# A change to a kernel

A Trainium2 kernel in raw Bass. Each change is traced through the code before it is run; then its result is given, and at the end why.

## The inputs

From the reference program:

~~~python
kernel_name = 'mk_gnn_preln_d2_gnn_r64_707eb5'
~~~

The reference program's inputs, by name, type and shape:

~~~text
x: float32 [100000, 32]
src: int32 [50000]
dst: int32 [50000]
edge_attr_2: float32 [50000, 2]
L0_gnn_weight: float32 [9, 32, 32]
L0_gnn_root_w: float32 [32, 32]
L0_gnn_root_b: float32 [32]
L1_gnn_W_gat: float32 [32, 256]
L1_gnn_att_src: float32 [8, 32]
L1_gnn_att_dst: float32 [8, 32]
L1_gnn_bias_gat: float32 [32]
L1_gnn_w1: float32 [32, 128]
L1_gnn_b1: float32 [128]
L1_gnn_w2: float32 [128, 32]
L1_gnn_b2: float32 [32]
L1_gnn_g1: float32 [32]
L1_gnn_be1: float32 [32]
L1_gnn_g2: float32 [32]
L1_gnn_be2: float32 [32]
~~~

## The kernel

This version passes the check below. Parts that the changes do not touch are left out, as marked.

~~~python
import concourse.bass as bass
from concourse import mybir
from concourse.alu_op_type import AluOpType as ALU
from contextlib import ExitStack
F32 = mybir.dt.float32
I32 = mybir.dt.int32
ACT = mybir.ActivationFunctionType
AX = mybir.AxisListType
N, E, F, H, HID, KS = 100000, 50000, 32, 8, 128, 9
P = 125
TN = N // P
NB, NJ, CE = 5, 5, 16
SE = NJ * CE
TE = NB * SE
NC = NB * NJ
CN = TN // NC
W = CE * F
G = CE // 4
GF = 4 * F
WT = G * P
# ... lines 21 to 27 stand in the diff
CREDIT = 4
class Uses:
    def __init__(self, depth=1):
        self.depth, self.base, self.n = depth, 0, 0
    def next(self):
        self.at = self.base + self.n
        self.room = self.at + CREDIT - min(self.n, self.depth - 1)
# ... lines 35 to 37 left out
    def loop(self, b, per):
        self.first = self.base + self.n
        self.base, self.n = self.first + b * per, 0
    def end(self, times, per):
        assert self.n == per, (self.n, per)
        self.base, self.n = self.first + times * per, 0
# ... lines 44 to 48 left out
def waves(name, before):
    out = []
    for w in range(NJ if name else 2):
        wave = {}
        for part, lag in (("n3", 2), ("n2", 1), ("n1", 0), ("e2", 1), ("e1", 0)):
# ... lines 54 to 57 left out
        out.append(wave)
# ... lines 59 to 63 left out
def gnn_program(nc, x, src, dst, edge_attr, w0, root_w, root_b, w_gat, att_src, att_dst, bias_gat,
# ... lines 65 to 73 left out
    edge_slots = lambda a: a.rearrange("(b p s) -> p b s", b=NB, p=P)
    with ExitStack() as ctx:
        sb = lambda name, shape, dt=F32: ctx.enter_context(nc.sbuf_tensor(name, shape, dt))
        ps = lambda name: ctx.enter_context(nc.psum_tensor(name, [128, 512], F32))
        sem = lambda name: ctx.enter_context(nc.semaphore(name))
# ... lines 79 to 86 left out
        basis = region2[:, 0:TE * KS]
        products = region2[:, TE * KS:TE * KS + 2 * KS * GF]
        w0_bd = region2[:, 5904:5904 + KS * GF]
        attr = region1[:, 0:800]
        hats = region1[:, 800:3200]
        row_f = region1[0:33, 3200:3200 + 2 * NB * P]
        row_s = region1[0:1, 4500:4500 + 2 * NB * P]
        whole = region1[0:33, 5800:5800 + NB * P]
        row_i = region1[0:1, 6500:6500 + 2 * NB * P].bitcast(I32)
        dst_i = region1[:, 7800:7800 + TE].bitcast(I32)
        dst_f = region1[:, 8200:8200 + TE]
# ... lines 98 to 100 left out
        ring = sb("ring", [128, NJ, W])
# ... lines 102 to 104 left out
        xT = sb("xT", [128, 3, WT]); hT = sb("hT", [128, 5, WT])
        sq = sb("sq", [128, 4, W]); hrow = sb("hrow", [128, 4, W])
        var = sb("var", [128, 4, CE]); std = sb("std", [128, 4, CE]); rstd = sb("rstd", [128, 4, CE])
        hid = sb("hid", [128, 4, WT])
        stage = sb("stage", [128, W])
        ident = sb("ident", [128, 128]); ident_bias = sb("ident_bias", [128, 128]); center = sb("center", [128, GF])
        root_bd = sb("root_bd", [128, GF])
        gat_bd = sb("gat_bd", [128, H * GF])
        base_bd = sb("base_bd", [128, GF])
        att_vec = sb("att_vec", [128, 2 * H])
        att_bd = sb("att_bd", [128, 4, 2 * H]); src_bd = sb("src_bd", [128, 4, H])
        w1_q = sb("w1_q", [128, 4, HID]); w2_c = sb("w2_c", [128, F])
        cols = sb("cols", [128, 8])
        ones = sb("ones", [128, 128])
        bias_row = sb("bias_row", [128, 2, W])
        g2_b = sb("g2_b", [128, F]); be2_b = sb("be2_b", [128, F])
        cont = sb("cont", [128, TE]); cont_next = sb("cont_next", [128, TE])
        head = sb("head", [128, TE]); tail = sb("tail", [128, TE])
        degree = sb("degree", [128, TE])
        scatter_to = sb("scatter_to", [128, TE], I32)
        row_cont = sb("row_cont", [33, NB * P]); row_pass = sb("row_pass", [33, NB * P])
        row_pass_back = sb("row_pass_back", [33, NB * P])
        tails = sb("tails", [128, NB * (F + 1)]); tails_row = sb("tails_row", [33, 1 + P])
        carry_in = sb("carry_in", [33, P]); carry_row = sb("carry_row", [128, P]); carry_last = sb("carry_last", [33, 1])
        carry = sb("carry", [128, NB * (F + 1)])
        next_i = sb("next_i", [128, NB], I32)
        rows = hid[:, :, :].rearrange("p t w -> p (t w)")
        a_tails, a_in, a_carry = rows[0:F + 1, 0:1 + NB * P], rows[0:F + 1, 640:640 + NB * P], rows[0:F + 1, 1280:1280 + NB * P]
        flat = nodes[:, :, :].rearrange("p j w -> p (j w)")
        s_tails, s_in, s_carry = flat[0:H, 0:1 + NB * P], flat[0:H, 640:640 + NB * P], flat[0:H, 1280:1280 + NB * P]
        T = [ps(f"T{i}") for i in range(2)]
# ... lines 136 to 141 stand in the diff
        index_in = [sem(f"index_in{j}") for j in range(NJ)]
        ring_used = sem("ring_used")
        ring_saved = [sem(f"ring_saved{j}") for j in range(NJ)]
        ring_filled = sem("ring_filled")
        nodes_in = [sem(f"nodes_in{j}") for j in range(NJ)]
        nodes_ready = sem("nodes_ready")
        base_ready = sem("base_ready")
        rows_used = sem("rows_used")
        nodes_out = [sem(f"nodes_out{j}") for j in range(NJ)]
        spare_zero = sem("spare_zero")
        t_ready = sem("t_ready"); t_done = sem("t_done")
        c_ready = sem("c_ready"); c_done = sem("c_done")
        v_ready = sem("v_ready"); v_done = sem("v_done")
        f_ready = sem("f_ready"); f_done = sem("f_done")
        sq_ready = sem("sq_ready"); var_ready = sem("var_ready"); std_ready = sem("std_ready")
        dve_step = sem("dve_step")
        tails_ready = sem("tails_ready"); carry_ready = sem("carry_ready")
        exp_ready = sem("exp_ready")
        cleared = sem("cleared")
        exp_in = sem("exp_in")
        softmax_done = sem("softmax_done")
        sum_ready = sem("sum_ready")
        row_ready = sem("row_ready")
        stage_ready = sem("stage_ready"); msgs_done = sem("msgs_done")
        block = ctx.enter_context(nc.Block())
        unit = lambda t, k: t[0:P, k, :]
        BOOT = 0
# ... lines 169 to 177 stand in the diff
                rows = of.rearrange("(b p j s) -> b p j s", b=NB, p=P, j=NJ)
# ... lines 179 to 190 stand in the diff
                load(root_bd[q, q], root_w)
                load(gat[q, :], w_gat)
                load(w1_q[q, t, :], w1)
                load(cols[q, 1:2], g1.rearrange("(f a) -> f a", a=1))
                load(cols[q, 2:3], be1.rearrange("(f a) -> f a", a=1))
            load(cols[:, 0:1], b1.rearrange("(f a) -> f a", a=1))
            load(w2_c[:, :], w2)
            for k, v in enumerate((att_src, att_dst)):
                load(att[:, k, :], v.rearrange("(a h) f -> a (h f)", a=1).to_broadcast([128, H * F]))
            for k, v in enumerate((g2, be2)):
                load((g2_b, be2_b)[k][0:P, :], v.rearrange("(a f) -> a f", a=1).to_broadcast([P, F]))
            for k, v in enumerate((bias_gat, b2)):
# ... lines 203 to 214 stand in the diff
                if more:
                    index_load(src, b + 1, j, (b + 1) * DMAS)
                sp.dma_start(spare_rows[bass.ds(c, 1), :, :].rearrange("a p w -> (a p) w"), stage[0:P, :]).then_inc(spare_zero, 16)
                sp.wait_ge(nodes_ready, c + 1)
                for to in (x1_rows, x1_plain):
                    sp.dma_start(to[:, bass.ds(c * 2 * W, 2 * W)], nodes[0:P, j, :]).then_inc(nodes_out[j], 16)
                if more:
                    sp.wait_ge(nodes_out[j], (b + 1) * 32)
                    sp.dma_start(nodes[0:P, j, :], x_rows[:, bass.ds((c + NJ) * 2 * W, 2 * W)]).then_inc(nodes_in[j], 16)
            with sp.Fori(0, NB - 1) as b:
                for j in range(NJ):
                    a_chunk(b, j, True)
            for j in range(NJ):
                a_chunk(NB - 1, j, False)
            for j in range(NJ):
                sp.wait_ge(nodes_out[j], NB * 32)
            def node_load(u, i):
                sp.dma_start(nodes[0:P, i, 0:W], x1_plain[:, bass.ds(u * W, W)]).then_inc(nodes_in[i], 16)
            def node_store(u, i, ready):
                sp.wait_ge(nodes_ready, ready)
                sp.dma_start(out_rows[:, bass.ds(u * W, W)], nodes[0:P, i, 0:W]).then_inc(nodes_out[i], 16)
# ... lines 236 to 243 left out
            def unit_turn(name, b, i):
# ... lines 245 to 247 left out
                if following and i < UNITS[following]:
                    sp.wait_ge(nodes_out[i], stored[name][i] + (b + 1) * 16)
                    node_load(FIRST[name] + (b + 1) * n + i if following == name else FIRST[following] + i, i)
            def base_save(c, j):
                sp.wait_ge(base_ready, c + 1)
                sp.dma_start(base_dst[bass.ds(c, 1), :, :].rearrange("a p w -> (a p) w"), nodes[0:P, j, W:2 * W]).then_inc(ring_saved[j], 16)
            def wave_moves(name, b, w, wave):
                if name == "B":
                    more = not isinstance(b, int) or b < NB - 1
                    index_load(dst if more else src, b + 1 if more else 0, w, (2 * NB + b + 1) * DMAS)
                    sp.dma_start(x1_dst[bass.ds(b * NJ + w, 1), :, :].rearrange("a p w -> (a p) w"), ring[0:P, w, :]).then_inc(ring_saved[w], 16)
# ... lines 259 to 284 left out
            def e_load(c, j):
                sp.dma_start(nodes[0:P, j, 0:W], x1_dst[bass.ds(c, 1), :, :].rearrange("a p w -> (a p) w")).then_inc(nodes_in[j], 16)
                sp.dma_start(nodes[0:P, j, W:2 * W], base_dst[bass.ds(c, 1), :, :].rearrange("a p w -> (a p) w")).then_inc(nodes_in[j], 16)
            for j in range(NJ):
                sp.wait_ge(nodes_out[j], OUT_DONE[j])
                sp.wait_ge(ring_saved[j], NB * 32)
            sp.wait_ge(softmax_done, 1)
            for j in range(NJ):
                e_load(j, j)
            with sp.Fori(0, NB - 1) as b:
                for j in range(NJ):
                    sp.wait_ge(rows_used, b * NJ + j + 1)
                    e_load((b + 1) * NJ + j, j)
            for j in range(NJ):
                sp.wait_ge(ring_dma[j], 5 * NB * DMAS)
        @block.gpsimd
        def _(pool):
            pool.memset(ident[:, :], 0.0).then_inc(boot_pe, 1)
            pool.memset(w0_bd[:, :], 0.0).then_inc(boot_pool, 1)
            pool.memset(root_bd[:, :], 0.0).then_inc(boot_pool, 1)
            pool.memset(w1_q[:, :, :], 0.0).then_inc(boot_pool, 1)
            pool.wait_ge(boot_pe, 1)
# ... lines 307 to 311 left out
            pool.iota(scatter_to[:, :], pattern=[[P * SE, NB], [1, SE]], base=N, channel_multiplier=SE).then_inc(boot_pool, 1)
            def gather(table, rows, j):
                pool.sem_inc(cleared, 1)
                for s in range(CE):
                    pool.indirect_dma_start(
                        out=ring[0:P, j, s * F:(s + 1) * F], out_offset=None, in_=table[:, :],
                        in_offset=bass.IndirectOffsetOnAxis(ap=index[0:P, j, s:s + 1], axis=0)).then_inc(ring_dma[j], 16)
# ... lines 319 to 328 left out
            with pool.Fori(0, NB) as b:
                for j in range(NJ):
                    pool.wait_ge(ring_filled, b * NJ + j + 1)
                    pool.sem_inc(cleared, 1)
                    for s in range(CE):
                        pool.indirect_dma_start(
                            out=x1_table[:, :], out_offset=bass.IndirectOffsetOnAxis(ap=index_out[0:P, j, s:s + 1], axis=0),
                            in_=ring[0:P, j, s * F:(s + 1) * F], in_offset=None, compute_op=ALU.add).then_inc(ring_dma[j], 16)
            for j in range(NJ):
                pool.wait_ge(ring_dma[j], 2 * NB * DMAS)
# ... lines 339 to 357 left out
            with pool.Fori(0, NB) as b:
                for j in range(NJ):
                    pool.wait_ge(ring_filled, NC + b * NJ + j + 1)
                    pool.sem_inc(cleared, 1)
                    for s in range(CE):
                        pool.indirect_dma_start(
                            out=out[:, :], out_offset=bass.IndirectOffsetOnAxis(ap=index_out[0:P, j, s:s + 1], axis=0),
                            in_=ring[0:P, j, s * F:(s + 1) * F], in_offset=None,
                            bounds_check=last_row, oob_is_err=False).then_inc(ring_dma[j], 16)
        @block.tensor
        def _(pe):
# ... lines 369 to 371 left out
            def transpose(rows, then=None):
                at, bank = tq.next()
                pe.wait_ge(t_done, tq.room)
                for g in range(G):
                    i = nc.tensor.transpose(T[bank][:, g * P:(g + 1) * P], rows[:, g * GF:(g + 1) * GF], ident[0:P, 0:P])
                    i.then_inc(t_ready, 1) if g == G - 1 else None
                return at
            def product(cols_T, right, n=GF, bias=None, t_at=None, frees=None):
                at, bank = cq.next()
                pe.wait_ge(c_done, cq.room)
                if t_at is not None:
                    pe.wait_ge(t_done, t_at + 1 + CREDIT)
                if bias is not None:
                    mm(C[bank][0:P, :], ones[:, 0:P], bias_row[:, bias, :], start=True, stop=True, skip_group_check=True)
                for g in range(G):
                    i = mm(C[bank][0:P, g * n:(g + 1) * n], cols_T[:, g * P:(g + 1) * P], right,
                           start=bias is None, stop=True, skip_group_check=True)
                    if g == 0 and frees is not None:
                        i.then_inc(frees, 1)
# ... lines 391 to 403 stand in the diff
                for t in quarters:
                    at, bank = fq.next()
                    pe.wait_ge(f_done, fq.room)
                    mm(V[4 - fq.depth + bank][:, 0:WT], w1_q[:, t, :], nT, start=True, stop=True).then_inc(f_ready, 1)
            def back(nT):
                at, bank = cq.next()
                pe.wait_ge(c_done, cq.room)
                mm(C[bank][0:P, :], ones[:, 0:P], bias_row[:, 1, :], start=True, stop=True, skip_group_check=True)
                for g in range(G):
                    mm(C[bank][0:P, g * GF:(g + 1) * GF], nT[:, g * P:(g + 1) * P], center[:, :], start=False, stop=True, skip_group_check=True)
# ... lines 414 to 419 left out
            def to_T(cols_T, right, t_at, bias=None, plus=None):
# ... lines 421 to 423 left out
                if plus is not None:
                    mm(T[bank][0:P, :], ident_bias[0:P + 1, 0:P], plus, start=True, stop=True, skip_group_check=True)
                else:
                    mm(T[bank][0:P, :], ones[:, 0:P], bias_row[:, bias, :], start=True, stop=True, skip_group_check=True)
                for g in range(G):
                    i = mm(T[bank][0:P, g * GF:(g + 1) * GF], cols_T[:, g * P:(g + 1) * P], right, start=False, stop=True, skip_group_check=True)
                i.then_inc(t_ready, 1)
            def values(j, g, pieces):
                for q in pieces:
                    at, bank = vq.next()
                    pe.wait_ge(v_done, vq.room)
                    mm(V[bank][0:P, 0:3 * GF], hT[:, HE[j], g * P:(g + 1) * P], w0_bd[:, q * 3 * GF:(q + 1) * 3 * GF],
                       start=True, stop=True).then_inc(v_ready, 1)
            st_t, st = {}, {}
            def a_wave(jx, jh, jv, b):
# ... lines 439 to 443 left out
                def center_rows(k):
                    if jx is not None:
                        if k == 0:
                            pe.wait_ge(ring_dma[jx], (b + 1) * DMAS)
# ... lines 448 to 496 left out
            def joins(m, n, tail_cols, carries_in):
                for half in (0, 1):
                    pe.wait_ge((tails_ready, carry_ready)[half], m + 1)
                    for bb in range(NB):
                        at, bank = tq.next()
                        pe.wait_ge(t_done, tq.room)
                        if half == 0:
                            nc.tensor.transpose(T[bank][0:n, 0:P], tail_cols[0:P, bb * n:(bb + 1) * n], ident[0:P, 0:P]).then_inc(t_ready, 1)
                        else:
                            nc.tensor.transpose(T[bank][0:P, 0:n], carries_in[:, bb * P:(bb + 1) * P], ident[0:n, 0:n]).then_inc(t_ready, 1)
            tq.restart()
            joins(0, F + 1, tails, a_carry)
            def wave_products(wave, loaded, gathered):
                t = {}
                if "n3" in wave:
                    pe.wait_ge(c_done, st["n2"] + 1 + CREDIT)
                    t["n3"] = transpose(unit(hrow, 2))
                if "n2" in wave:
                    pe.wait_ge(c_done, st["n1"] + 1 + CREDIT)
                    t["n2"] = transpose(unit(hrow, 1))
                if "n3" in wave:
                    pe.wait_ge(t_done, t["n3"] + 1 + CREDIT)
                    hidden(xT[:, 2, :])
                if "n2" in wave:
                    st["n2"] = product(hT[:, 1, :], base_bd[:, :], bias=0, t_at=t["n2"])
                if "n1" in wave:
                    pe.wait_ge(nodes_in[wave["n1"][1]], loaded(wave["n1"]))
                    t["n1"] = transpose(nodes[0:P, wave["n1"][1], 0:W])
                if "e2" in wave:
                    pe.wait_ge(c_done, st["e1"] + 1 + CREDIT)
# ... lines 527 to 532 stand in the diff
                    to_T(hT[:, 0, :], base_bd[:, :], bias=0, t_at=t["e2"])
                    product(hT[:, 0, :], att_bd[:, :, :].rearrange("f t h -> f (t h)"), n=8 * H)
# ... lines 535 to 542 stand in the diff
            def wave_block(name, before, b):
                for wave in waves(name, before):
                    wave_products(wave, lambda unit_of: loads[unit_of[1]] + (b + 1) * 16,
                                  ({"B": 2, "D": 3}.get(name, 0) * NB + b + 1) * DMAS)
            before = None
            for name in "CBD":
                per = PER[name]
# ... lines 550 to 583 left out
            def e_block(x_block, y_block):
# ... lines 585 to 607 left out
                if x:
# ... lines 609 to 611 left out
                    nc.tensor.transpose(T[bank][:, 0:P], tails[0:P, 0:128], ident[0:P, 0:P]).then_inc(t_ready, 1)
                if y:
                    back(xT[:, 2, :])
                if x:
# ... lines 616 to 618 left out
                    nc.tensor.transpose(T[bank][0:P, 0:128], carry_row[:, :], ident[:, :]).then_inc(t_ready, 1)
# ... lines 620 to 627 left out
        def _(act):
# ... lines 629 to 631 left out
            act.wait_ge(boot_dve, 4)
            def evac(to, rows=128, width=WT, func=ACT.Copy, **kw):
                at, bank = tq.next()
                act.wait_ge(t_ready, at + 1)
                nc.scalar.activation(to, T[bank][0:rows, 0:width], func, **kw).then_inc(t_done, 1)
            def square(k, rows=None):
# ... lines 638 to 641 left out
                nc.scalar.activation(unit(sq, k), rows, ACT.Square).then_inc(sq_ready, 1)
            def root(k):
                at, _ = nq.next()
                act.wait_ge(var_ready, at + 1)
                nc.scalar.activation(unit(std, k), unit(var, k), ACT.Sqrt, scale=1.0 / F, bias=cols[0:P, 3:4]).then_inc(std_ready, 1)
            def hidden(quarters=range(4)):
                for t in quarters:
                    at, bank = fq.next()
                    act.wait_ge(f_ready, at + 1)
                    nc.scalar.activation(hid[:, t, :], V[4 - fq.depth + bank][:, 0:WT], ACT.Relu, bias=cols[:, 0:1]).then_inc(f_done, 1)
            def affine():
                evac(xT[:, 2, :], func=ACT.Identity, scale=cols[:, 1:2], bias=cols[:, 2:3])
            def a_wave(jx, jh):
                x, h = jx is not None, jh is not None
                if h: evac(hT[:, HE[jh], :]); evac(hT[:, 1, :]); root(2)
                if x: evac(xT[:, 0, :]); square(0)
                if h: evac(nodes[0:P, jh, 0:W], rows=P, width=W); evac(hT[:, 2, :])
                if x: root(0); evac(xT[:, 1, :]); square(1)
                if h:
                    evac(nodes[0:P, jh, W:2 * W], rows=P, width=W)
                    act.wait_ge(t_done, tq.at + 1 + CREDIT)
                    act.sem_inc(nodes_ready, 1)
                if x: root(1); evac(xT[:, 2, :]); square(2)
            def a_block(first, last=False):
                for w in range(2 if last else NJ):
                    a_wave(None if last else w, None if first and w == 0 or last and w == 1 else (w - 1) % NJ)
# ... lines 668 to 671 left out
                a_block(False)
                tq.end(NB - 1, 8 * NJ); cq.end(NB - 1, 3 * NJ); nq.end(NB - 1, 3 * NJ)
            a_block(False, True)
            def joins(n, to_rows):
                for bb in range(NB):
                    evac(to_rows[:, 1 + bb * P:1 + (bb + 1) * P], rows=n, width=P)
                for bb in range(NB):
# ... lines 679 to 688 stand in the diff
                    if "n1" in wave: evac(xT[:, 1, :])
# ... lines 690 to 695 stand in the diff
                            evac(nodes[0:P, wave["e2"][1], W:2 * W], rows=P, width=W)
# ... lines 697 to 704 stand in the diff
                per = PER[name]
                tq.restart(); cq.restart(); fq.restart()
                wave_block(name, before)
                with act.Fori(0, NB - 1) as b:
                    tq.loop(b, per["t"]); cq.loop(b, per["c"]); fq.loop(b, per["f"]); nq.loop(b, per["n"])
                    wave_block(name, name)
                    tq.end(NB - 1, per["t"]); cq.end(NB - 1, per["c"]); fq.end(NB - 1, per["f"]); nq.end(NB - 1, per["n"])
# ... lines 712 to 723 left out
            def e_block(x_block, y_block):
                x, y = x_block is not None, y_block is not None
                if x:
                    x_stage(x_block * NJ)
                    evac(hT[:, DIFF_T[0], :])
                for j in range(NJ):
# ... lines 730 to 732 left out
                    if y:
                        act.wait_ge(sum_ready, y_block * NJ + j + 1)
                        square(2, unit(hrow, 1))
                    if y2: hidden((0, 1))
                    if y2 and j > 1: root(3)
                    if y: root(2)
                    if y2: hidden((2, 3))
                    if more: evac(hT[:, DIFF_T[j + 1], :])
                    if y2: square(3)
                if y: affine(); hidden(); root(3)
                if x: evac(tails_row[0:F, 1:1 + P], rows=F, width=P)
                if y: square(3)
                if x: evac(carry[0:P, 0:F], rows=P, width=F)
                if y: root(3)
# ... lines 747 to 754 left out
        def _(dve):
            v = nc.vector
            steps = Uses()
            R = NB * P
            tq, cq, vq, nq, rq = Uses(2), Uses(2), Uses(4), Uses(), Uses(2)
            slots = lambda a: a.rearrange("p (s f) -> p s f", f=F)
            wide = lambda a: a.unsqueeze(2).to_broadcast([P, CE, F])
            def step(i):
                at, _ = steps.next()
                i.then_inc(dve_step, 1)
                dve.wait_ge(dve_step, at + 1)
# ... lines 766 to 786 stand in the diff
                step(v.tensor_tensor(tmp, gat[:, :], att[:, k, :], ALU.mult))
                step(v.tensor_reduce(att_vec[:, k * H:(k + 1) * H], heads(tmp), AX.X, ALU.add))
            for t in range(4):
                q = slice(t * F, (t + 1) * F)
                v.tensor_copy(att_bd[q, t, :], att_vec[q, :])
                v.tensor_copy(src_bd[q, t, :], att_vec[q, 0:H])
            mean = hrow[:, 1, 0:H]
            step(v.tensor_reduce(mean, heads(gat[:, :]), AX.X, ALU.add))
            step(v.tensor_scalar(mean, mean, 1.0 / F, None, ALU.mult))
            step(v.tensor_tensor(heads(tmp), heads(gat[:, :]), mean.unsqueeze(2).to_broadcast([128, H, F]), ALU.subtract))
            for t in range(4):
                q = slice(t * F, (t + 1) * F)
                i = v.tensor_scalar(gat_bd[q, :].rearrange("p (h t o) -> p h t o", h=H, t=4)[:, :, t, :], heads(hrow[q, 0, 0:H * F]),
                                    1.0 / H, None, ALU.mult)
            step(i)
            step(v.tensor_reduce(base_bd[:, :], gat_bd[:, :].rearrange("p (h c) -> p c h", h=H), AX.X, ALU.add))
            v.tensor_tensor(base_bd[:, :], base_bd[:, :], center[:, :], ALU.add)
            m1 = hrow[:, 2, 0:1]
            step(v.tensor_reduce(m1, w2_c[:, :], AX.X, ALU.add))
            step(v.tensor_scalar(m1, m1, 1.0 / F, None, ALU.mult))
            v.tensor_tensor(w2_c[:, :], w2_c[:, :], m1.to_broadcast([128, F]), ALU.subtract)
            for k in range(2):
                m2 = hrow[0:1, 2, 1 + k:2 + k]
                step(v.tensor_reduce(m2, bias_row[0:1, k, 0:F], AX.X, ALU.add))
                step(v.tensor_scalar(m2, m2, 1.0 / F, None, ALU.mult))
                step(v.tensor_tensor(bias_row[0:1, k, 0:F], bias_row[0:1, k, 0:F], m2.to_broadcast([1, F]), ALU.subtract))
# ... lines 813 to 860 stand in the diff
                dve.wait_ge(sq_ready, at + 1)
                v.tensor_reduce(unit(var, k), slots(unit(sq, k)), AX.X, ALU.add).then_inc(var_ready, 1)
                return at
            def scale_of(k, at):
                dve.wait_ge(std_ready, at + 1)
                step(v.reciprocal(unit(rstd, k), unit(std, k)))
# ... lines 867 to 870 left out
            def relu_rows(k, at):
                _, rows = bank_ready()
                scale_of(k, at)
                v.scalar_tensor_tensor(out=slots(unit(hrow, k)), in0=slots(rows), scalar=0.0, in1=wide(unit(rstd, k)),
                                       op0=ALU.max, op1=ALU.mult).then_inc(c_done, 1)
            def rows_over_std(k, at):
                at_c, rows = bank_ready()
                scale_of(k, at)
                v.tensor_tensor(slots(unit(hrow, k)), slots(rows), wide(unit(rstd, k)), ALU.mult).then_inc(c_done, 1)
                return at_c
            def scan_block(rows, b):
                here = bass.ds(b * SE, SE)
                feature = rows[0:P, :].rearrange("p (t f) -> p t f", f=F)
                dve.wait_ge(msgs_done, rq.at + 1 + CREDIT)
                for f in range(F):
                    i = v.tensor_tensor_scan(feature[:, here, f], cont[0:P, here], feature[:, here, f], 0.0, ALU.mult, ALU.add)
                step(i)
                return feature
            def join_rows(tails_in, joined_in, out_rows_, n, op, forward=True):
# ... lines 890 to 892 left out
                if forward:
                    step(v.tensor_tensor(joined_in, tails_in[:, 0:R], row_cont[0:n, :], ALU.mult))
                    v.tensor_tensor_scan(out_rows_, row_pass[0:n, :], joined_in, 0.0, ALU.mult, op).then_inc(carry_ready, 1)
                else:
                    v.memset(joined_in[:, R - 1:R], 0.0)
                    step(v.tensor_tensor(joined_in[:, 0:R - 1], tails_in[:, 2:R + 1], row_cont[0:n, 1:R], ALU.mult))
                    v.tensor_tensor_scan(out_rows_[:, ::-1], row_pass_back[0:n, ::-1], joined_in[:, ::-1], 0.0, ALU.mult, op).then_inc(carry_ready, 1)
# ... lines 900 to 902 left out
            def a_wave(x, cv):
                pending = []
                def products_of(g):
                    rq.next()
                    dve.wait_ge(msgs_done, rq.room)
                    for q in range(3):
                        at, bank = vq.next()
                        dve.wait_ge(v_ready, at + 1)
                        to = (g % 2) * KS * GF + q * 3 * GF
                        v.tensor_tensor(products[0:P, to:to + 3 * GF].rearrange("p (k o) -> p k o", o=F),
                                        V[bank][0:P, 0:3 * GF].rearrange("p (k o) -> p k o", o=F),
                                        basis[0:P, bass.ds((cv * G + g) * 4 * KS + q * 12, 12)].unsqueeze(2).to_broadcast([P, 12, F]),
                                        ALU.mult).then_inc(v_done, 1)
                    pending.append((g, at))
                def sum_of():
                    g, at = pending.pop(0)
                    dve.wait_ge(v_done, at + 1 + CREDIT)
                    v.tensor_reduce(msgs[0:P, bass.ds(cv * W + g * GF, GF)],
                                    products[0:P, (g % 2) * KS * GF:(g % 2 + 1) * KS * GF].rearrange("p (k c) -> p c k", k=KS),
                                    AX.X, ALU.add).then_inc(msgs_done, 1)
# ... lines 923 to 934 left out
            def a_block(b, first, last=False):
                for w in range(2 if last else NJ):
                    a_wave(not last, None if first and w < 2 else b * NJ + w - 2)
                    if w == 1 and not first:
# ... lines 939 to 949 left out
            v.tensor_copy(tails[0:P, :].rearrange("p (b f) -> p b f", f=F + 1)[:, :, 0:F],
                          msgs[0:P, :].rearrange("p (b s f) -> p b s f", b=NB, f=F)[:, :, SE - 1, :])
            step(v.tensor_tensor_scan(degree[0:P, :], cont[0:P, :], ones[0:P, 0:1].to_broadcast([P, TE]), 0.0, ALU.mult, ALU.add))
            v.memset(a_tails[:, 0:1], 0.0)
            v.tensor_copy(tails[0:P, :].rearrange("p (b f) -> p b f", f=F + 1)[:, :, F], by_block(degree)[:, :, SE - 1]).then_inc(tails_ready, 1)
            tq.base += 8 * NC
            join_rows(a_tails, a_in, a_carry, F + 1, ALU.add)
            masked_degree = hrow[0:P, 0, 0:TE]
            step(v.tensor_tensor(masked_degree.rearrange("p (b s) -> p b s", b=NB), by_block(head),
                                 block_carry[:, :, F:F + 1].to_broadcast([P, NB, SE]), ALU.mult))
            step(v.tensor_tensor(degree[0:P, :], degree[0:P, :], masked_degree, ALU.add))
# ... lines 961 to 968 stand in the diff
            heads_of = lambda a: a[0:P, :].rearrange("p (h t) -> p h t", h=H)
            def logits_dst(c):
                now = bass.ds(c * CE, CE)
                v.tensor_copy(diff[0:P, bass.ds(c * W, W)], unit(hrow, 0))
                _, rows = bank_ready()
                logits = rows[:, 0:2 * H * CE].rearrange("p (s h) -> p h s", h=2 * H)
                step(v.tensor_copy(heads_of(beta)[:, :, now], logits[:, H:2 * H, :]))
                own = heads_of(self_logit)[:, :, now]
                v.tensor_tensor(own, logits[:, 0:H, :], heads_of(beta)[:, :, now], ALU.add).then_inc(c_done, 1)
                dve.wait_ge(c_done, cq.at + 1 + CREDIT)
                step(v.scalar_tensor_tensor(out=own, in0=own, scalar=SLOPE, in1=own, op0=ALU.mult, op1=ALU.max))
            def logits_src(c):
                now = bass.ds(c * CE, CE)
                v.tensor_tensor(diff[0:P, bass.ds(c * W, W)], unit(hrow, 0), diff[0:P, bass.ds(c * W, W)], ALU.subtract)
                _, rows = bank_ready()
                bt = heads_of(beta)[:, :, now]
                v.tensor_tensor(bt, rows[:, 0:H * CE].rearrange("p (s h) -> p h s", h=H), bt, ALU.add).then_inc(c_done, 1)
                dve.wait_ge(c_done, cq.at + 1 + CREDIT)
                step(v.scalar_tensor_tensor(out=bt, in0=bt, scalar=SLOPE, in1=bt, op0=ALU.mult, op1=ALU.max))
                step(v.tensor_tensor(bt, bt, heads_of(self_logit)[:, :, now], ALU.subtract))
            st = {}
            def wave_rows(name, b, w, wave):
                if name == "C":
                    c = b * NJ + w
                    dve.wait_ge(ring_dma[w], NB * DMAS + b * DMAS)
                    to = ring[0:P, w, :]
                    step(v.tensor_tensor(slots(to), carry[0:P, bass.ds(b * (F + 1), F)].unsqueeze(1).to_broadcast([P, CE, F]),
                                         wide(head[0:P, bass.ds(c * CE, CE)]), ALU.mult))
                    step(v.tensor_tensor(to, to, msgs[0:P, bass.ds(c * W, W)], ALU.add))
                    v.tensor_tensor(slots(to), slots(to), wide(degree[0:P, bass.ds(c * CE, CE)]), ALU.mult)
                    v.tensor_copy(index_out[0:P, w, :], scatter_to[0:P, bass.ds(c * CE, CE)]).then_inc(ring_filled, 1)
# ... lines 1000 to 1074 left out
            def x_products(c, g, pending):
                rq.next()
                dve.wait_ge(msgs_done, rq.room)
                for q in range(2):
                    at, bank = vq.next()
                    dve.wait_ge(v_ready, at + 1)
                    to = (g % 2) * H * GF + q * 512
                    v.tensor_tensor(weighted[0:P, to:to + 512].rearrange("p (h t o) -> p h t o", h=4, t=4),
                                    VE[bank][0:P, :].rearrange("p (h t o) -> p h t o", h=4, t=4),
                                    heads_of(beta)[:, 4 * q:4 * q + 4, bass.ds(c * CE + 4 * g, 4)].unsqueeze(3).to_broadcast([P, 4, 4, F]),
                                    ALU.mult).then_inc(v_done, 1)
                pending.append((g, at))
            def x_sum(c, pending):
                g, at = pending.pop(0)
                dve.wait_ge(v_done, at + 1 + CREDIT)
                v.tensor_reduce(diff[0:P, bass.ds(c * W + g * GF, GF)],
                                weighted[0:P, (g % 2) * H * GF:(g % 2 + 1) * H * GF].rearrange("p (h c) -> p c h", h=H),
                                AX.X, ALU.add).then_inc(msgs_done, 1)
            def e_block(x_block, y_block):
                x, y = x_block is not None, y_block is not None
                pending, spreads = [], {}
                def y_sum(j):
# ... lines 1097 to 1103 left out
                    v.tensor_tensor(unit(hrow, 1), unit(hrow, 1), nodes[0:P, j, W:2 * W], ALU.add).then_inc(sum_ready, 1)
                def y_norm(j):
                    scale_of(2, spreads["sum"])
                    v.tensor_tensor(slots(unit(hrow, NORMED[j % 2])), slots(unit(hrow, 1)), wide(unit(rstd, 2)), ALU.mult).then_inc(row_ready, 1)
                def y_finish(j):
                    dve.wait_ge(ring_dma[j], (4 * NB + y_block) * DMAS)
# ... lines 1110 to 1127 left out
                if x:
                    feature = scan_block(diff, x_block)
                    v.tensor_copy(tails[0:P, 0:F].rearrange("p (a f) -> p a f", a=1),
                                  feature[:, bass.ds(x_block * SE + SE - 1, 1), :]).then_inc(tails_ready, 1)
                if y:
                    y_finish(NJ - 2)
                if x:
# ... lines 1135 to 1138 left out
                    v.tensor_tensor_scan(carry_row[0:F, :], row_pass[0:F, bass.ds(x_block * P, P)], carry_in[0:F, :], carry_last[0:F, 0:1],
                                         ALU.mult, ALU.add).then_inc(carry_ready, 1)
# ... lines 1141 to 1160 left out
def kernel(**inputs):
# ... lines 1162 to 1166 left out
    for name in _INS:
        a = np.ascontiguousarray(inputs[name])
        arrays[f"in_{name}"] = a
        args.append(nc.dram_tensor(f"in_{name}", a.shape, mybir.dt.from_np(a.dtype), kind="ExternalInput").ap())
# ... lines 1171 to 1174 left out
~~~

## The check

Each version is built for the chip and then run in the instruction-level simulator with its race detector on. The run must end, and the outputs must be finite and agree with the reference within bounds. A version can fail by a data race, a semaphore race, a deadlock, NaN or inf, wrong values, a read of memory that it has not written, or a refusal by the build. The simulator fills memory that was never written with NaN and refuses most reads of bytes that still belong to an earlier tile. The race detector takes semaphore waits and drains, with what follows from them, as order. Queue order serves between TensorE's matmuls and transposes, except in the row-tile case below; on another engine it does not order a compute instruction's write after an earlier compute instruction's read, whatever the distance. It also counts as data races, when nothing orders them, two engines on one PSUM bank and 32-partition quadrant, reads included; two matmuls from different row tiles of one tiling mode into one bank and quadrant; and two Pool instructions in which different Q7 cores both read or both write the same 16 partitions, the cores being counted from each operand's start partition. A wait on an engine's compute instruction covers its earlier compute instructions. Most reads of SBUF or PSUM bytes last written under another tensor's name are refused, padding included.

## Change 1, to the kernel above

~~~diff
--- before.py
+++ after.py
@@ -21,7 +21,7 @@
 EPS = 1e-5
 SLOPE = 0.2
 DMAS = 16 * CE
-N_BOOT = 2 + 6 * 4 + 2 + 2 + 2 + 3 + 2 + 2
+N_BOOT = 6 * 4 + 2 + 2 + 2 + 3
 UNITS = {"C": 4, "B": 3, "D": 3}
 FIRST = {"C": 0, "B": 20, "D": 35}
 OUT_DONE = [NB * 32 + 16 * NB * sum(j < n for n in UNITS.values()) for j in range(NJ)]
@@ -136,6 +136,7 @@
         C = [ps(f"C{i}") for i in range(2)]
         V = [ps(f"V{i}") for i in range(4)]
         VE = [V[0], V[1], C[1], T[1]]
+        edges_in = sem("edges_in"); ends_in = sem("ends_in")
         boot_dma = sem("boot_dma"); boot_pool = sem("boot_pool"); boot_dve = sem("boot_dve")
         boot_pe = sem("boot_pe"); boot_act = sem("boot_act")
         ring_dma = [sem(f"ring_dma{j}") for j in range(NJ)]
@@ -169,9 +170,9 @@
         @block.sync
         def _(sp):
             n = [0]
-            def load(to, frm, **kw):
-                sp.dma_start(to, frm, **kw).then_inc(boot_dma, 16)
-                n[0] += 1
+            def load(to, frm, done=None, **kw):
+                sp.dma_start(to, frm, **kw).then_inc(done or boot_dma, 16)
+                n[0] += done is None
             def index_load(of, b, j, done):
                 if done is not None:
                     sp.wait_ge(ring_dma[j], done)
@@ -179,12 +180,18 @@
                 sp.dma_start(index[0:P, j, :], rows[b, :, j, :] if isinstance(b, int) else rows[bass.ds(b, 1), :, j, :]).then_inc(index_in[j], 16)
             for j in range(NJ):
                 index_load(src, 0, j, None)
-            load(dst_i[0:P, :].rearrange("p (b s) -> p b s", b=NB), edge_slots(dst))
-            load(attr[0:P, :].rearrange("p (b s) -> p b s", b=NB), edge_attr.rearrange("(b p s) a -> p b (s a)", b=NB, p=P))
+            load(dst_i[0:P, :].rearrange("p (b s) -> p b s", b=NB), edge_slots(dst), edges_in)
+            load(attr[0:P, :].rearrange("p (b s) -> p b s", b=NB), edge_attr.rearrange("(b p s) a -> p b (s a)", b=NB, p=P), edges_in)
             for j in range(NJ):
                 sp.dma_start(nodes[0:P, j, :], x_rows[:, j * 2 * W:(j + 1) * 2 * W]).then_inc(nodes_in[j], 16)
+            sp.wait_ge(boot_dve, 1)
+            ends = dst.rearrange("(c s) -> s c", s=SE)
+            load(row_i[0:1, 0:NB * P], ends[0:1, :], ends_in, allow_slow_non_contiguous=True)
+            load(row_i[0:1, NB * P:2 * NB * P], ends[SE - 1:SE, :], ends_in, allow_slow_non_contiguous=True)
+            first = ends[0, :].rearrange("(b p) -> p b", b=NB)
+            load(next_i[0:P - 1, :], first[1:P, :], ends_in, allow_slow_non_contiguous=True)
+            load(next_i[P - 1:P, 0:NB - 1], first[0:1, 1:NB], ends_in, allow_slow_non_contiguous=True)
             sp.wait_ge(boot_pool, 3)
-            sp.wait_ge(boot_dve, 1)
             for t in range(4):
                 q = slice(t * F, (t + 1) * F)
                 load(w0_bd[q, :].rearrange("f (k t o) -> f k t o", k=KS, t=4)[:, :, t, :], w0.rearrange("k f o -> f k o"))
@@ -203,12 +210,6 @@
                 load(bias_row[0:1, k, 0:F], v.rearrange("(a f) -> a f", a=1))
             load(nodes[P:P + 1, :, :].rearrange("a j (s f) -> a (j s) f", f=F),
                  root_b.rearrange("(a b f) -> a b f", a=1, b=1).to_broadcast([1, NJ * 2 * CE, F]))
-            ends = dst.rearrange("(c s) -> s c", s=SE)
-            load(row_i[0:1, 0:NB * P], ends[0:1, :], allow_slow_non_contiguous=True)
-            load(row_i[0:1, NB * P:2 * NB * P], ends[SE - 1:SE, :], allow_slow_non_contiguous=True)
-            first = ends[0, :].rearrange("(b p) -> p b", b=NB)
-            load(next_i[0:P - 1, :], first[1:P, :], allow_slow_non_contiguous=True)
-            load(next_i[P - 1:P, 0:NB - 1], first[0:1, 1:NB], allow_slow_non_contiguous=True)
             assert n[0] == N_BOOT, n[0]
             def a_chunk(b, j, more):
                 c = b * NJ + j
@@ -391,13 +392,13 @@
                 i.then_inc(c_ready, 1)
                 return at
             pe.wait_ge(boot_pool, 6)
-            pe.wait_ge(boot_dma, 16 * N_BOOT)
             pe.wait_ge(boot_dve, 2)
-            nc.tensor.transpose(T[0][:, 0:GF], root_bd[:, :], ident[:, :]).then_inc(boot_pe, 1)
             for m in range(2):
                 for q, (lo, hi) in enumerate(((0, 4 * P), (4 * P, NB * P))):
                     mm(V[2 * m + q][0:33, 0:hi - lo], ones[0:1, 0:33], row_s[0:1, m * NB * P + lo:m * NB * P + hi],
                        start=True, stop=True).then_inc(boot_pe, 1)
+            pe.wait_ge(boot_dma, 16 * N_BOOT)
+            nc.tensor.transpose(T[0][:, 0:GF], root_bd[:, :], ident[:, :]).then_inc(boot_pe, 1)
             pe.wait_ge(boot_dve, 4)
             pe.wait_ge(t_done, CREDIT)
             def hidden(nT, quarters=range(4)):
@@ -527,6 +528,9 @@
                     t["e2"] = transpose(unit(hrow, 0))
                 if "n1" in wave:
                     st["n1"] = product(xT[:, 1, :], center[:, :], t_at=t["n1"])
+                if "e1" in wave:
+                    pe.wait_ge(ring_dma[wave["e1"][1]], gathered)
+                    t["e1"] = transpose(unit(ring, wave["e1"][1]))
                 if "n3" in wave:
                     back(xT[:, 2, :])
                 if "e2" in wave and wave["e2"][0] == "B":
@@ -535,8 +539,6 @@
                 elif "e2" in wave:
                     product(hT[:, 0, :], src_bd[:, :, :].rearrange("f t h -> f (t h)"), n=4 * H, t_at=t["e2"])
                 if "e1" in wave:
-                    pe.wait_ge(ring_dma[wave["e1"][1]], gathered)
-                    t["e1"] = transpose(unit(ring, wave["e1"][1]))
                     st["e1"] = product(xT[:, 0, :], center[:, :], t_at=t["e1"], frees=ring_used)
             pe.wait_ge(v_done, 12 * NC + CREDIT)
             loads = [NB * 16] * NJ
@@ -679,10 +681,12 @@
                     evac(carry[0:P, bb * n:(bb + 1) * n], rows=P, width=n)
             tq.restart()
             joins(F + 1, a_tails)
+            late = []
             def wave_block(name, before):
                 for wave in waves(name, before):
                     if "n3" in wave: affine()
                     if "n2" in wave: evac(hT[:, 1, :])
+                    if late: root(late.pop())
                     if "e2" in wave: root(0)
                     if "n3" in wave: hidden()
                     if "n2" in wave: square(2)
@@ -690,6 +694,7 @@
                     if "e2" in wave: evac(hT[:, 0, :])
                     if "n2" in wave: root(2)
                     if "n1" in wave: square(1); root(1)
+                    if "e1" in wave: evac(xT[:, 0, :])
                     if "n3" in wave: square(3)
                     if "e2" in wave:
                         if wave["e2"][0] == "B":
@@ -697,8 +702,8 @@
                             act.wait_ge(t_done, tq.at + 1 + CREDIT)
                             act.sem_inc(base_ready, 1)
                         cq.next()
-                    if "e1" in wave: evac(xT[:, 0, :])
-                    if "n3" in wave: root(3)
+                    if "n3" in wave and "e1" in wave: root(3)
+                    elif "n3" in wave: late.append(3)
                     if "e1" in wave: square(0)
             before = None
             for name in "CBD":
@@ -766,21 +771,66 @@
             dve.sem_inc(c_done, CREDIT)
             dve.sem_inc(v_done, CREDIT)
             dve.sem_inc(msgs_done, CREDIT)
-            for a, value in ((ones, 1.0), (gat_bd, 0.0), (center, 0.0), (att_bd, 0.0), (src_bd, 0.0), (bias_row, 0.0),
+            v.memset(bias_row[:, :, :], 0.0)
+            v.memset(next_i[:, :], -1).then_inc(boot_dve, 1)
+            for a, value in ((ones, 1.0), (gat_bd, 0.0), (center, 0.0), (att_bd, 0.0), (src_bd, 0.0),
                              (stage, 0.0), (cont, 0.0), (cont_next, 0.0), (row_cont, 0.0), (row_pass, 0.0),
                              (row_pass_back, 0.0), (tails_row, 0.0), (carry_last, 0.0), (tails, 0.0), (carry_row, 0.0)):
-                v.memset(a[:, :] if len(a.shape) == 2 else a[:, :, :], value)
-            v.memset(next_i[:, :], -1).then_inc(boot_dve, 1)
-            dve.wait_ge(boot_dve, 1)
+                i = v.memset(a[:, :] if len(a.shape) == 2 else a[:, :, :], value)
+            step(i)
             for t in range(4):
                 q = slice(t * F, (t + 1) * F)
                 i = v.memset(center[q, q], 1.0 / F)
             step(i)
             dve.wait_ge(boot_pool, 6)
+            step(v.tensor_tensor(center[:, :], ident[:, :], center[:, :], ALU.subtract))
+            dve.wait_ge(ends_in, 64)
+            v.tensor_copy(row_s, row_i[0:1, :]).then_inc(boot_dve, 1)
+            dve.wait_ge(edges_in, 32)
+            u = attr[0:P, :]
+            hat = hats[0:P, :].rearrange("p (k t a) -> p a k t", a=2, k=3)
+            of = lambda k: hats[0:P, k * 2 * TE:(k + 1) * 2 * TE]
+            step(v.tensor_scalar(u, u, 1.0, 0.0, ALU.min, ALU.max))
+            v.tensor_scalar(of(0), u, -2.0, 1.0, ALU.mult, ALU.add)
+            v.tensor_scalar(of(1), u, 0.5, None, ALU.subtract)
+            step(v.tensor_scalar(of(2), u, 1.0, 2.0, ALU.subtract, ALU.mult))
+            v.tensor_scalar(of(0), of(0), 0.0, None, ALU.max)
+            v.tensor_scalar(of(2), of(2), 1.0, 0.0, ALU.add, ALU.max)
+            step(v.scalar_tensor_tensor(out=of(1), in0=of(1), scalar=-1.0, in1=of(1), op0=ALU.mult, op1=ALU.max))
+            step(v.tensor_scalar(of(1), of(1), -2.0, 1.0, ALU.mult, ALU.add))
+            for k in range(KS):
+                i = v.tensor_tensor(basis[0:P, :].rearrange("p (g k t) -> p g k t", k=KS, t=4)[:, :, k, :],
+                                    hat[:, 0, k // 3, :].rearrange("p (g t) -> p g t", t=4),
+                                    hat[:, 1, k % 3, :].rearrange("p (g t) -> p g t", t=4), ALU.mult)
+            step(i)
+            step(v.tensor_copy(dst_f[0:P, :], dst_i[0:P, :]))
+            blocks = lambda a: a[0:P, :].rearrange("p (b s) -> p b s", b=NB)
+            d = blocks(dst_f)
+            same = (d[:, :, 1:SE], d[:, :, 0:SE - 1])
+            v.tensor_tensor(blocks(cont)[:, :, 1:SE], *same, ALU.is_equal)
+            v.tensor_tensor(blocks(cont_next)[:, :, 0:SE - 1], *same, ALU.is_equal)
+            v.tensor_tensor(blocks(head), d, d[:, :, 0:1].to_broadcast([P, NB, SE]), ALU.is_equal)
+            v.tensor_tensor(blocks(tail), d, d[:, :, SE - 1:SE].to_broadcast([P, NB, SE]), ALU.is_equal)
+            nxt, on, spare = hrow[0:P, 0, 0:NB], hrow[0:P, 1, 0:TE], hrow[0:P, 2, 0:TE]
+            v.tensor_copy(nxt, next_i[0:P, :])
+            step(v.tensor_copy(spare, scatter_to[0:P, :]))
+            step(v.tensor_copy(on, cont_next[0:P, :]))
+            step(v.tensor_tensor(on.rearrange("p (b s) -> p b s", b=NB)[:, :, SE - 1], d[:, :, SE - 1], nxt, ALU.is_equal))
+            step(v.tensor_tensor(spare, spare, dst_f[0:P, :], ALU.subtract))
+            step(v.tensor_tensor(spare, spare, on, ALU.mult))
+            step(v.tensor_tensor(spare, spare, dst_f[0:P, :], ALU.add))
+            v.tensor_copy(scatter_to[0:P, :], spare)
+            dve.wait_ge(boot_pe, 5)
+            for m in range(2):
+                v.tensor_copy(row_f[:, m * NB * P:m * NB * P + 4 * P], V[2 * m][0:33, 0:4 * P])
+                i = v.tensor_copy(row_f[:, m * NB * P + 4 * P:(m + 1) * NB * P], V[2 * m + 1][0:33, 0:P])
+            step(i)
+            v.tensor_tensor(row_cont[:, 1:R], row_f[:, 1:R], row_f[:, R:2 * R - 1], ALU.is_equal)
+            step(v.tensor_tensor(whole, row_f[:, 0:R], row_f[:, R:2 * R], ALU.is_equal))
+            v.tensor_tensor(row_pass[:, 1:R], row_cont[:, 1:R], whole[:, 0:R - 1], ALU.mult)
+            v.tensor_tensor(row_pass_back[:, 0:R - 1], row_cont[:, 1:R], whole[:, 1:R], ALU.mult)
             dve.wait_ge(boot_dma, 16 * N_BOOT)
             v.memset(cols[:, 3:4], EPS)
-            step(v.tensor_tensor(center[:, :], ident[:, :], center[:, :], ALU.subtract))
-            v.tensor_copy(row_s, row_i[0:1, :]).then_inc(boot_dve, 1)
             tmp = hrow[:, 0, 0:H * F]
             heads = lambda a: a.rearrange("p (h f) -> p h f", f=F)
             for k in range(2):
@@ -813,48 +863,8 @@
             for k in range(2):
                 i = v.tensor_copy(bias_row[0:1, k, F:W].rearrange("p (s f) -> p s f", f=F),
                                   bias_row[0:1, k, 0:F].unsqueeze(1).to_broadcast([1, CE - 1, F]))
-            step(v.tensor_copy(dst_f[0:P, :], dst_i[0:P, :]))
-            blocks = lambda a: a[0:P, :].rearrange("p (b s) -> p b s", b=NB)
-            d = blocks(dst_f)
-            same = (d[:, :, 1:SE], d[:, :, 0:SE - 1])
-            v.tensor_tensor(blocks(cont)[:, :, 1:SE], *same, ALU.is_equal)
-            v.tensor_tensor(blocks(cont_next)[:, :, 0:SE - 1], *same, ALU.is_equal)
-            v.tensor_tensor(blocks(head), d, d[:, :, 0:1].to_broadcast([P, NB, SE]), ALU.is_equal)
-            v.tensor_tensor(blocks(tail), d, d[:, :, SE - 1:SE].to_broadcast([P, NB, SE]), ALU.is_equal)
-            nxt, on, spare = hrow[0:P, 0, 0:NB], hrow[0:P, 1, 0:TE], hrow[0:P, 2, 0:TE]
-            v.tensor_copy(nxt, next_i[0:P, :])
-            step(v.tensor_copy(spare, scatter_to[0:P, :]))
-            step(v.tensor_copy(on, cont_next[0:P, :]))
-            step(v.tensor_tensor(on.rearrange("p (b s) -> p b s", b=NB)[:, :, SE - 1], d[:, :, SE - 1], nxt, ALU.is_equal))
-            step(v.tensor_tensor(spare, spare, dst_f[0:P, :], ALU.subtract))
-            step(v.tensor_tensor(spare, spare, on, ALU.mult))
-            step(v.tensor_tensor(spare, spare, dst_f[0:P, :], ALU.add))
-            v.tensor_copy(scatter_to[0:P, :], spare)
             dve.wait_ge(boot_pe, 6)
-            v.tensor_copy(root_bd[:, :], T[0][:, 0:GF])
-            for m in range(2):
-                v.tensor_copy(row_f[:, m * NB * P:m * NB * P + 4 * P], V[2 * m][0:33, 0:4 * P])
-                i = v.tensor_copy(row_f[:, m * NB * P + 4 * P:(m + 1) * NB * P], V[2 * m + 1][0:33, 0:P])
-            step(i)
-            v.tensor_tensor(row_cont[:, 1:R], row_f[:, 1:R], row_f[:, R:2 * R - 1], ALU.is_equal)
-            step(v.tensor_tensor(whole, row_f[:, 0:R], row_f[:, R:2 * R], ALU.is_equal))
-            v.tensor_tensor(row_pass[:, 1:R], row_cont[:, 1:R], whole[:, 0:R - 1], ALU.mult)
-            v.tensor_tensor(row_pass_back[:, 0:R - 1], row_cont[:, 1:R], whole[:, 1:R], ALU.mult)
-            step(v.tensor_scalar(attr[0:P, :], attr[0:P, :], 1.0, 0.0, ALU.min, ALU.max))
-            hat = hats[0:P, :].rearrange("p (a k t) -> p a k t", a=2, k=3)
-            for a in range(2):
-                for k in range(3):
-                    u = attr[0:P, :].rearrange("p (t a) -> p a t", a=2)[:, a, :]
-                    i = v.tensor_scalar(hat[:, a, k, :], u, 0.5 * k, None, ALU.subtract)
-            step(i)
-            step(v.scalar_tensor_tensor(out=hats[0:P, :], in0=hats[0:P, :], scalar=-1.0, in1=hats[0:P, :], op0=ALU.mult, op1=ALU.max))
-            step(v.tensor_scalar(hats[0:P, :], hats[0:P, :], -2.0, 1.0, ALU.mult, ALU.add))
-            step(v.tensor_scalar(hats[0:P, :], hats[0:P, :], 0.0, None, ALU.max))
-            for k in range(KS):
-                i = v.tensor_tensor(basis[0:P, :].rearrange("p (g k t) -> p g k t", k=KS, t=4)[:, :, k, :],
-                                    hat[:, 0, k // 3, :].rearrange("p (g t) -> p g t", t=4),
-                                    hat[:, 1, k % 3, :].rearrange("p (g t) -> p g t", t=4), ALU.mult)
-            step(i)
+            step(v.tensor_copy(root_bd[:, :], T[0][:, 0:GF]))
             v.memset(var[:, :, :], 0.0).then_inc(boot_dve, 2)
             def spread(k):
                 at, _ = nq.next()
@@ -961,8 +971,8 @@
             step(v.tensor_scalar(degree[0:P, :], degree[0:P, :], 1.0, None, ALU.max))
             step(v.reciprocal(degree[0:P, :], degree[0:P, :]))
             def finish_rows(x1_part, to, at, signal):
+                at_c = rows_over_std(3, at)
                 v.tensor_tensor(slots(x1_part), slots(x1_part), be2_b[0:P, :].unsqueeze(1).to_broadcast([P, CE, F]), ALU.add)
-                at_c = rows_over_std(3, at)
                 dve.wait_ge(c_done, at_c + 1 + CREDIT)
                 step(v.tensor_tensor(slots(unit(hrow, 3)), slots(unit(hrow, 3)), g2_b[0:P, :].unsqueeze(1).to_broadcast([P, CE, F]), ALU.mult))
                 v.tensor_tensor(to, x1_part, unit(hrow, 3), ALU.add).then_inc(signal, 1)
~~~

### Trace

1. Hunks in order.
 - `N_BOOT` loses six.
 - New semaphores `edges_in` and `ends_in`.
 - `load` takes a `done` semaphore.
 - The edge and end loads move forward, behind `boot_dve` 1 where they need it.
 - PE runs the row matmuls before the `boot_dma` wait and the `root_bd` transpose.
 - The PE wave's e1 transpose moves ahead of `back` and `to_T`.
 - ACT gains `late` and moves `evac(xT[:, 0, :])`.
 - The DVE boot is reordered: `bias_row` and `next_i` memsets first, the signal, then the other memsets, then the edge work, then the weights. The hats get a new layout.
 - `finish_rows` swaps two instructions.

2. Load count. Per t there are six loads, 24 in all; then b1 and w2 make 2, attention 2, g2/be2 2, biases plus root_b 3. The sum is 33, equal to `6 * 4 + 2 + 2 + 2 + 3`. `edges_in` gets two DMAs, 32. `ends_in` gets four, 64. Both DVE waits ask for the full totals, as the Trainium skill's DMA page requires.

3. Boot semaphores. `boot_dve` reaches 1 at the `next_i` memset, 2 at `row_s`, 4 at the `var` memset. SP waits for 1, PE for 2 and then 4. `boot_pe` has 1 from the Pool `ident` memset, 5 after the four matmuls, 6 after the transpose. DVE waits for 5 before reading V and for 6 before reading T[0]. No cycle appears: `row_s` needs `ends_in`, which needs only `boot_dve` 1, and `boot_pool` 6, which needs only Pool's own instructions.

4. PE boot operands. `ones` is memset before `step(i)`, hence before `boot_dve` 2. `root_bd` is read after `boot_dma`. While DVE reads the V banks PE may write T[0], a different bank. Later V and T use follows `boot_dve` 4. Closed.

5. What did the old signal at `boot_dve` 1 cover? Formerly every memset in the list preceded it, `(stage, 0.0)` included, and SP waited for it. Now only `bias_row` and `next_i` precede it. The targets of SP's DMAs are fine: `bias_row` and `next_i` are before it, and `w0_bd`, `root_bd`, `w1_q` are covered by `boot_pool` 3. SP also reads one member of the list as a source: `sp.dma_start(spare_rows[...], stage[0:P, :])` in `a_chunk`.

6. Is that `stage` read ordered by another path? SP on the first trip, b = 0, j = 0: after the boot loads comes `index_load(src, b + 1, j, (b + 1) * DMAS)`, which waits `ring_dma[0]` >= 256, then the `stage` DMA. The waits `nodes_ready` and `nodes_out` come after it. SP never waits for `boot_dve` 2 or 4, nor for `boot_dma`, `dve_step` or `t_done`. The value 256 on `ring_dma[0]` comes from the 16 Pool gathers of chunk 0. `gather` itself only increments `cleared` and issues the indirect DMAs; its index comes from SP's `index_in`. For chunk 0 the ring has no earlier user whose release would bring in PE or DVE. The Pool lines just before the gather loop are left out, so a DVE wait there cannot be excluded; none is printed. On the printed lines the DVE memset of `stage` and the DMA that reads it are unordered.

7. The hat arithmetic. TE = 400, so each `of(k)` is 800 columns, and 3 of them fill `hats`. With u clipped, `of(0)` = max(1-2u, 0), `of(1)` = 1-2|u-0.5|, `of(2)` = max(2(u-1)+1, 0). These equal the old relu(1-2|u-k/2|) for k = 0, 1, 2. `(k t a)` matches attr's interleaved order. The `step` after each stage covers the earlier instructions, which matters because the Trainium skill's vector page says the automatic DRAIN does not make a same-engine read after write safe.

8. DVE scratch. `hrow` rows 0 to 2 hold `nxt`, `on`, `spare` before the weight code reuses them as `tmp`, `mean` and `m1`. The step after the `row_f` copies lies between, so the last `spare` read is finished. `gat` and `att` are placed in omitted lines, so their overlap with `hats`, now written earlier, cannot be settled.

9. T queue in the waves. PE issues n3, n2, n1, e2, e1, then `to_T`; ACT evacuates n3, n2, n1, e2, e1, then the `nodes` rows. The banks pair up. `tq.at` at `base_ready` is still the `to_T` use. Could ACT overwrite `xT[:, 0, :]` under the previous e1 product? Its `t_ready` wait is on a later PE instruction, which covers that product. The C order is unchanged.

10. `late`. It is filled only when a wave has n3 without e1. The membership lines of `waves` are omitted; D's three units finish n3 by w = 4 with lag 2, so the drain likely has none. No root order change is shown.

11. `finish_rows`. The in-place add now follows `rows_over_std`; the `step` on the g2 multiply completes after it and precedes the final add. Ordered.

12. Weighing. Counts, arithmetic and queue pairing hold. The exposed place is `stage`: its zeroing moved behind the only DVE signal that SP takes before reading it. Timing would probably still give zeros, since 16 gathers take far longer than the memsets, but the detector goes by order, not by time. A data race is the forecast, with the omitted Pool lines as the chief doubt.

Verdict before the run: it fails with a data race (chance of passing: 30 in 100).

### Result

The version failed with a data race.

~~~text
RaceCondition: Single-core race (core 0)
READ(stage) without proper synchronization with prior op WRITE(stage) which is DVE instruction #8, but this READ is only synchronized with DVE instructions through #2. The current op is SDMA packets on HWDGE queue of SP (qSPDynamicHW) engines 0,1,2,3,4 (#50 on engine 0).
Prior Instruction I-8792 : DVE Memset out=[dt.float32@stage_set:[[512, 128], [1, 512]]] mode=Const constant=0 
Current Instruction I-126 :  SP DMACopy out=[dt.float32@x1_table_set:R[SP_tmp_124][[512, 125], [1, 512]], R64[SP_bcreg1_lo:SP_bcreg1_hi]] in=[dt.float32@stage_set:[[512, 125], [1, 512]], R64[SP_bcreg1_lo:SP_bcreg1_hi]] queue=qSPDynamicHW mode=Copy oob_is_err=True cce_op=AluOpType.bypass single_packet=False ant_dge_precooked=True  update:S[spare_zero]+=16
~~~

## Trying a fix

Steps 5 and 6 found this fault. DVE #8 is the `stage` memset: `bias_row` is #1, `next_i` #2, and `stage` the sixth in the list. I-126 reads it ordered only through #2, `boot_dve` 1. The zeroing must precede that signal again; no other printed list member is such a source.

~~~diff
--- before.py
+++ after.py
@@ -773,7 +773,8 @@
             dve.sem_inc(msgs_done, CREDIT)
             v.memset(bias_row[:, :, :], 0.0)
+            v.memset(stage[:, :], 0.0)
             v.memset(next_i[:, :], -1).then_inc(boot_dve, 1)
             for a, value in ((ones, 1.0), (gat_bd, 0.0), (center, 0.0), (att_bd, 0.0), (src_bd, 0.0),
-                             (stage, 0.0), (cont, 0.0), (cont_next, 0.0), (row_cont, 0.0), (row_pass, 0.0),
+                             (cont, 0.0), (cont_next, 0.0), (row_cont, 0.0), (row_pass, 0.0),
                              (row_pass_back, 0.0), (tails_row, 0.0), (carry_last, 0.0), (tails, 0.0), (carry_row, 0.0)):
                 i = v.memset(a[:, :] if len(a.shape) == 2 else a[:, :, :], value)
~~~

The `stage` memset now precedes `next_i`, whose increment SP awaits, so every `stage` DMA follows the zeroing. No semaphore count or space total changes, and `step(i)` still covers the remaining memsets. The risk is a second fault hidden by the first: the earlier `hats` writes against the unprinted places of `gat` and `att`, the earlier e1 gather wait in the waves, or `late`. The printed orders speak for a pass. Chance of passing: 80 in 100.

The patched version passed the check.

The run confirms that zeroing `stage` before the `next_i` memset, whose increment SP awaits, closes the fault; the patched version was not run on a chip. This cures it by ordering the real write before the read. The word "must" before the patch is too strict: an SP wait for `boot_dve` 2 ahead of the `a_chunk` calls would also order the read, since that increment comes after the whole list. What the patch gives up: the first `boot_dve` signal, and the SP loads behind it, again follow one more memset. The forecast's other risks did not show, though no run tested those hunks alone.

## Why change 1 failed

A wait covers only the instructions up to the one that signalled: that comes from the check and the message. Before the change the first `boot_dve` increment stood after the whole memset list, so SP's one wait protected the `a_chunk` read. The Trainium skill's overview says engines run in parallel and unsynchronised access to the same memory is a real hazard, so a chip has no order here either; whether timing would expose stale rows is not run.

The trace in hindsight. Steps 5 and 6 decided it, by listing what `boot_dve` 1 used to cover and finding the `stage` DMA with no other wait. One item of step 1 is false: only the end loads move forward; the two edge loads keep their place and only change their semaphore to `edges_in`. Step 6's doubt about left-out Pool lines is settled by the message. Step 10 rested on left-out lines of `waves`, and step 8 left the `gat` and `att` placement open; the patched version passed with both unchanged, which shows that neither fails the check, not what the left-out lines hold. The remark in step 12 that timing would give zeros is a guess, not run.

To carry over. When a signal moves ahead of instructions it used to follow, list the buffers they read or write, and check each later access that conflicts and took its order from that signal, DMA sources and targets included, for another wait.
